# A change to a kernel

A Trainium2 kernel in raw Bass. Each change is traced through the code before it is run; then its result is given, and at the end why.

## The inputs

From the reference program:

~~~python
kernel_name = 'mk_seq_preln_d1_jaxref_r8_7ce3b1'
~~~

The reference program's inputs, by name, type and shape:

~~~text
L0_attn_x: float32 [4, 1024, 128]
L0_attn_Wqkv: float32 [128, 384]
L0_attn_Wout: float32 [128, 128]
L0_ffn_group_centroids: float32 [8, 128]
L0_ffn_expert_centroids: float32 [32, 128]
L0_ffn_bias: float32 [32]
L0_ffn_wg: float32 [32, 128, 256]
L0_ffn_wu: float32 [32, 128, 256]
L0_ffn_wd: float32 [32, 256, 128]
L0_ffn_sg: float32 [128, 256]
L0_ffn_su: float32 [128, 256]
L0_ffn_sd: float32 [256, 128]
~~~

## The kernel

This version passes the check below. Parts that the changes do not touch are left out, as marked.

~~~python
from collections import namedtuple
from contextlib import ExitStack
import concourse.bass as bass
from concourse import mybir
F32 = mybir.dt.float32
F32R = mybir.dt.float32r
BF16 = mybir.dt.bfloat16
U32 = mybir.dt.uint32
ALU = mybir.AluOpType
ACT = mybir.ActivationFunctionType
AX = mybir.AxisListType
P = 128
H, DH, WIN = 16, 8, 64
# ... lines 14 to 19 left out
PEN_ROW = 7 * DH
NU = H // 4
NEG = -1e30
NE, NGR, TOPG, TOPK = 32, 8, 4, 4
EPG = NE // NGR
FF = 256
# ... lines 26 to 29 left out
def constants(N, T):
    import numpy as np
    cap = max(1, int(N / NE * TOPK * 1.25))
    p = np.arange(P)
    theta = (1.0 / np.float32(10000.0) ** (np.arange(HALF, dtype=np.float32) / np.float32(HALF))).astype(np.float32)
    pos = (np.arange(N) % T).astype(np.float32)
    freq = (pos[:, None] * theta[None, :]).astype(np.float32)
    per_tile = lambda a: a.reshape(N // P, P, HALF).transpose(1, 0, 2).reshape(P, -1)
    pen = np.zeros((P, N // P), np.float32)
    pen[PEN_ROW::STRIP, ::T // P] = NEG
    kb = np.arange(P)[None, :]
    qb = np.arange(WIN)[:, None]
    comb = np.zeros((P, P), np.float32)
    comb[:WIN] = np.where((kb > qb) & (kb <= qb + WIN), 0.0, NEG)
    head_rows = np.zeros((P, H), np.float32)
    for part in range(3):
        head_rows[WIN + part * H:WIN + (part + 1) * H] = np.eye(H)
    fields = {
# ... lines 48 to 50 left out
        "ident": np.eye(P),
        "before": (p[:, None] < p[None, :]),
        "maskq": np.where((kb > p[:, None] % WIN) & (kb <= p[:, None] % WIN + WIN), 0.0, NEG),
        "comb": comb,
        "head_rows": head_rows,
        "eye2": np.concatenate([np.eye(P)[:, :WIN], np.eye(P)[:, :WIN]], 1),
        "numbers": np.tile(np.arange(NE), (P, 1)),
        "pair": ((np.arange(N // P)[None, :, None] * P + p[:, None, None]) * TOPK + np.arange(TOPK)).reshape(P, -1),
# ... lines 59 to 64 left out
def block_kernel(nc, x, w_qkv, w_out, group_c, expert_c, bias, w_g, w_u, w_d, s_g, s_u, s_d, const, out, where, cap):
    BT, T, D = x.shape
    N = BT * T
    NT = N // P
    NSLOT = NE * cap
    ST = cap // P
    SPAN = P + WIN
    ROW = D + 1
# ... lines 73 to 79 stand in the diff
    slots_d = nc.dram_tensor("expert_slots", [NSLOT, ROW], F32, kind="Internal").ap()
    pairs_d = nc.dram_tensor("pair_results", [N * TOPK, D], F32, kind="Internal").ap()
    slots_v = slots_d.rearrange("(e p j) c -> e p (j c)", p=P, j=ST)
    pairs_v = pairs_d.rearrange("(t p k) d -> t p (k d)", p=P, k=TOPK)
    with ExitStack() as ctx:
        def sb(name, shape, dt=F32):
            return ctx.enter_context(nc.sbuf_tensor(name, shape, dt))
        def sem(name):
            return ctx.enter_context(nc.semaphore(name))
        bank = [ctx.enter_context(nc.psum_tensor(f"bank{i}", [P, 512], F32)) for i in range(8)]
        x_all = sb("x_all", [P, NT, D])
        xfT_all = sb("xfT_all", [P, N])
        gates = sb("gates", [P, NT, TOPK])
        cst = sb("cst", [P, const.shape[1]])
        def field(name):
            at, n = where[name]
            return cst[:, at:at + n]
        cos = field("cos").rearrange("p (t i) -> p t i", i=HALF)
        sin = field("sin").rearrange("p (t i) -> p t i", i=HALF)
        pen = field("pen")
        ident = field("ident")
        numbers = field("numbers")
        pair = field("pair").rearrange("p (t k) -> p t k", k=TOPK)
        wqkv = sb("wqkv", [P, 3 * D])
        wout = sb("wout", [P, D])
        ident_b = sb("ident_b", [P, P], BF16)
        before_b = sb("before_b", [P, P], BF16)
        ones_b = sb("ones_b", [P, P], BF16)
        maskq_b = sb("maskq_b", [P, P], BF16)
        comb_st = sb("comb_st", [P, H, P], BF16)
        comb_mv = sb("comb_mv", [P, 2, P], BF16)
        cent = sb("cent", [NGR + NE, D])
        cent_sq = sb("cent_sq", [NGR + NE, D])
        cent_n = sb("cent_n", [NGR + NE, 4])
        centT = sb("centT", [P, NGR + NE])
# ... lines 115 to 123 left out
        xn = sb("xn", [P, 2, D])
        xnT = sb("xnT", [P, 2, P])
        ra = sb("ra", [P, 2 * D])
        rb = sb("rb", [P, 2 * D])
        rr = sb("rr", [P, 2, 2 * D])
        r1 = sb("r1", [P, 2 * D])
        qk = sb("qk", [P, 2, 2, H, 8, DH], BF16)
        qT = sb("qT", [P, 2, NG, P], BF16)
        kT = sb("kT", [P, 2, NG, SPAN], BF16)
        v_cur = sb("v_cur", [P, 2, H, 32])
        v_mix = sb("v_mix", [P, 2, H, 32])
        mx = sb("mx", [P, 2, H])
        nm = sb("nm", [P, H])
        mp = sb("mp", [P, 2, 3, H], BF16)
        pt = sb("pt", [P, 2, NU, 512])
        pvT = sb("pvT", [P, 2, 512])
        rec = sb("rec", [P, H])
        on = sb("on", [P, 2, D])
        oT = sb("oT", [P, 2, P])
        xfe = sb("xfe", [P, 2, TOPK, ROW])
        xfT = sb("xfT", [P, 2, P])
        sc = sb("sc", [P, NGR + NE])
# ... lines 146 to 149 left out
        geq = sb("geq", [P, NGR, TOPG])
        gsel = sb("gsel", [P, NGR])
        gpen = sb("gpen", [P, NGR])
        em8 = sb("em8", [P, 8])
        ei8 = sb("ei8", [P, 8], U32)
        ed4 = sb("ed4", [P, 2, TOPK])
        ex4 = sb("ex4", [P, 2, TOPK])
        exs = sb("exs", [P, 2, 1])
        exr = sb("exr", [P, 1])
        oh = sb("oh", [P, TOPK, NE])
        msel = sb("msel", [P, 2, NE], BF16)
        macc = sb("macc", [P, 2, NE], BF16)
        ohp = sb("ohp", [P, TOPK, NE])
        posk = sb("posk", [P, TOPK])
        keep = sb("keep", [P, TOPK])
        slotf = sb("slotf", [P, TOPK])
        slotf2 = sb("slotf2", [P, TOPK])
        sidx = sb("sidx", [P, 2, TOPK], U32)
        sgw = sb("sgw", [P, FF])
        suw = sb("suw", [P, FF])
        sdw = sb("sdw", [P, 2, D])
        wgu = sb("wgu", [P, 2, 2, FF])
        wdn = sb("wdn", [P, 2, 2, D])
        sact = sb("sact", [P, 2, 2, 512])
        fill = sb("fill", [P, ST, ROW])
        xg = sb("xg", [P, 2, ST, ROW])
        wgu_parts = sb("wgu_parts", [P, 2, 2, 2, FF], F32R)
        xgT_parts = sb("xgT_parts", [P, 2, 2, cap], F32R)
        hact = sb("hact", [P, 2, 2, cap])
# ... lines 179 to 187 stand in the diff
        xfT_done xfT_evac xfT_kept router_done sc_ready route gate_exp gate_done sel_ready acc_ready pos_done
        pos_read slots slot_ready sh_gu sh_act sh_mul sh_down sh_added
        xgT_done xgT_hi xgT_lo wgu_hi wgu_lo gu_done h_act h_mul down_done y_evac ypair_ready yidx_ready comb_step stored""".split()
        S = namedtuple("Semaphores", names)(*[sem(n) for n in names])
        dispatched = [sem(f"dispatched{b}") for b in range(2)]
        wgu_arrived = [sem(f"wgu_arrived{b}") for b in range(2)]
# ... lines 194 to 200 stand in the diff
        def hold(eng):
            eng.nop(nofuse=True)
        def attention_steps(eng, step):
            FIRST = 6
            LAST = FIRST + (NT - 1 - FIRST) // 2 * 2
            def straight(tau):
                step(tau, *[tile_of((tau - k) // 2, (tau - k) % 2) if 0 <= tau - k < NT else None
                            for k in range(-1, 5)])
            for tau in range(-1, FIRST):
                straight(tau)
            with eng.Fori(0, (LAST - FIRST) // 2) as i:
# ... lines 212 to 214 left out
            for tau in range(LAST, NT + 4):
                straight(tau)
        def lagged_steps(eng, step, count, ahead):
# ... lines 218 to 224 left out
            with eng.Fori(0, (LAST - FIRST) // 2) as i:
# ... lines 226 to 229 left out
        def shared_steps(step, start, end):
            for m in range(start, end + 1):
                step(tile_of(m // 2, m % 2) if m < end else None,
                     tile_of((m - 1) // 2, (m - 1) % 2) if m > start else None)
        block = ctx.enter_context(nc.Block())
        @block.sync
# ... lines 236 to 241 stand in the diff
            def load_wdn(e, c):
                sp.dma_start(wdn[:, c], w_d[e].rearrange("(h p) n -> p h n", p=P)).then_inc(wdn_arrived[c], 16)
            def load_slots(e, c):
                sp.dma_start(xg[:, c].rearrange("p j c -> p (j c)"), slots_v[e]).then_inc(xg_arrived[c], 16)
            sp.wait_ge(S.fill_done, 2)
            with sp.Fori(0, NE) as e:
                sp.dma_start(slots_v[e], fill[:, :, :].rearrange("p j c -> p (j c)")).then_inc(S.filled, 16)
            sp.wait_ge(S.zero_done, 1)
            with sp.Fori(0, NT) as t:
                sp.dma_start(pairs_v[t], rload[:, 0].rearrange("p k d -> p (k d)")).then_inc(S.zeroed, 16)
# ... lines 252 to 254 left out
            for b in range(2):
                sp.wait_ge(dispatched[b], 16 * TOPK * (NT // 2))
            for e in range(2):
                load_slots(e, e)
            def reload(e, c):
                sp.wait_ge(S.xgT_done, 2 * (e - 1))
                sp.wait_ge(S.ypair_ready, e - 1)
                load_slots(e, c)
                sp.wait_ge(S.wgu_lo, e - 1)
                load_wgu(e, c)
            def reload_down(e, c):
                sp.wait_ge(S.down_done, e - 1)
                load_wdn(e, c)
            reload(2, 0)
            with sp.Fori(0, (NE - 4) // 2) as i:
# ... lines 270 to 272 left out
            reload(NE - 1, 1)
            reload_down(NE - 2, 0)
            reload_down(NE - 1, 1)
# ... lines 276 to 292 stand in the diff
            pool.wait_ge(S.cent_sum, 1)
            pool.wait_ge(S.cent_len, 1)
            g.tensor_scalar(cent_n[:, 1:2], cent_n[:, 0:1], 1e-24, None, ALU.max).then_inc(S.cent_len, 1)
            pool.wait_ge(S.cent_len, 2)
            g.tensor_tensor(cent_n[:, 2:3], cent_n[:, 1:2], mhalf[0:NGR + NE, 0:1], ALU.pow).then_inc(S.cent_len, 1)
            def step(tau, tn, tf, tp, ts, tw, tr):
                if tf is not None:
# ... lines 300 to 303 left out
                    g.tensor_tensor(rr[:, b], ra[:, :], rb[:, :], ALU.add).then_inc(S.rope_r, 1)
                if tr is not None:
                    pool.wait_ge(S.xfT_evac, tr.n + 1)
                    hold(pool)
                    g.tensor_copy(xfT_all[:, bass.ts(tr.n, P)], xfT[:, tr.b]).then_inc(S.xfT_kept, 1)
                if tw is not None or tn is not None:
# ... lines 310 to 315 left out
                    if isinstance(tau, int) and tau == -1:
                        pool.wait_ge(S.cent_len, 1)
                    g.tensor_tensor(pout[:, c, lo:hi], pin[:, c, lo:hi], mhalf[:, lo:hi], ALU.pow)\
                     .then_inc(S.pow_done, 1)
                if tf is not None:
                    pool.wait_ge(S.split_mid, 2 * tf.n + 2)
                    r = r1[:, :].rearrange("p (w h d) -> p w h d", w=2, h=H)
                    g.tensor_tensor(qk[:, tf.b, 0, :, 2, :], r[:, 0], qk[:, tf.b, 0, :, 4, :], ALU.subtract)\
                     .then_inc(S.split_lo, 1)
                    g.tensor_tensor(qk[:, tf.b, 1, :, 6, :], r[:, 1], qk[:, tf.b, 1, :, 4, :], ALU.subtract)\
                     .then_inc(S.split_lo, 1)
                if tw is not None:
                    wait(pool, dispatched[tw.b], 16 * TOPK * tw.half)
                    hold(pool)
                    g.tensor_copy(xfe[:, tw.b, :, D:ROW], pair[:, bass.ds(tw.n, 1), :].rearrange("p o k -> p k o"))\
                     .then_inc(S.xfe_id, 1)
                if tr is not None:
                    if isinstance(tr.n, int) and tr.n == 0:
                        pool.wait_ge(S.filled, 16 * NE)
# ... lines 335 to 339 left out
                    for k in range(TOPK):
                        g.indirect_dma_start(
                            out=slots_d, out_offset=bass.IndirectOffsetOnAxis(ap=sidx[:, tr.b, k:k + 1], axis=0),
# ... lines 343 to 345 left out
            pool.wait_ge(S.zeroed, 16 * NT)
            with pool.Fori(0, NE // 2) as i:
                for c in range(2):
# ... lines 349 to 352 left out
                    for j in range(ST):
                        g.indirect_dma_start(
                            out=pairs_d, out_offset=bass.IndirectOffsetOnAxis(ap=yidx[:, c, j:j + 1], axis=0),
                            in_=yout[:, c, j, :], in_offset=None, bounds_check=N * TOPK - 1,
                            oob_is_err=False).then_inc(y_sent[c], 16)
        @block.scalar
        def _(act):
# ... lines 360 to 375 stand in the diff
                    wait(act, S.router_done, tr.n - 1)
                    wait(act, S.xfT_kept, tr.n - 1)
                    a.copy(xfT[:, tr.b], bank[4][:, 3 * D:3 * D + P]).then_inc(S.xfT_evac, 1)
                if tf is not None:
                    act.wait_ge(S.xnT_done, tf.n + 1)
                    wait(act, S.qkv_done, tf.n - 1)
                    a.copy(xnT[:, tf.b], bank[3][:, 2 * P:3 * P]).then_inc(S.xnT_evac, 1)
                if tp is not None:
# ... lines 384 to 386 left out
                    a.copy(kT[:, tp.b, :, WIN:SPAN], bank[6][:, :].bitcast(BF16).rearrange("p (g t) -> p g t", g=NG))\
                     .then_inc(S.kT_evac, 1)
                if tr is not None:
                    act.wait_ge(S.xf_ready, tr.n + 1)
                    a.copy(xfe[:, tr.b, 1:TOPK, 0:D], xfe[:, tr.b, 0:1, 0:D].broadcast_to([P, TOPK - 1, D]))\
                     .then_inc(S.xf_copied, 1)
                if tw is not None:
                    act.wait_ge(S.oT_done, tw.n + 1)
                    wait(act, S.wout_done, tw.n - 1)
                    a.copy(oT[:, tw.b], bank[3][:, 0:P]).then_inc(S.oT_evac, 1)
# ... lines 397 to 402 stand in the diff
                               rr[:, tf.b, w * D:(w + 1) * D].rearrange("p (h d) -> p h d", h=H)
                               .unsqueeze(2).broadcast_to([P, H, 3, DH])).then_inc(S.split_hi, 1)
                def exponentials(u):
# ... lines 406 to 420 left out
                if ts is not None:
                    act.wait_ge(S.pv_done, ts.n + 1)
                    wait(act, S.pvT_done, ts.n - 1)
                    a.copy(pvT[:, ts.b], bank[7][:, :]).then_inc(S.pv_evac, 1)
                if tp is not None:
                    act.wait_ge(S.mT_done, tp.n + 1)
                    wait(act, S.p2_scores, NU * (tp.n - 1))
                    a.copy(comb_mv[WIN:WIN + 3 * H, tp.b, :], bank[1][:, :].bitcast(BF16)[0:3 * H, 0:P])\
                     .then_inc(S.mT_evac, 1)
                if tf is not None:
                    b = tf.b
                    v = bank[4][:, 2 * D:3 * D].rearrange("p (h d) -> p h d", h=H)
# ... lines 433 to 435 left out
                    a.copy(v_cur[:, b, :, 0:DH], v).then_inc(S.v_evac, 1)
                    a.copy(v_mix[WIN:P, b, :, 0:DH], v[0:WIN]).then_inc(S.v_evac, 1)
                    if not isinstance(tf.n, int) or tf.n:
                        act.wait_ge(S.v_evac, 2 * tf.n)
                        a.copy(v_mix[0:WIN, b, :, 0:DH], v_cur[WIN:P, 1 - b, :, 0:DH]).then_inc(S.v_prev, 1)
                    wait(act, S.p2_scores, NU * (tf.n - 1))
                    act.wait_ge(S.qkT_done, 2 * tf.n + 1)
                    a.copy(qT[:, b], bank[5][:, :].bitcast(BF16).rearrange("p (g t) -> p g t", g=NG))\
                     .then_inc(S.qT_evac, 1)
            attention_steps(act, step)
            def shared_step(m, _):
                if m is not None:
                    for h in range(2):
                        act.wait_ge(S.sh_gu, 4 * m.n + (2 * h + 1))
                        wait(act, S.sh_down, m.n - 1)
                        a.activation(sact[:, m.b, h], bank[h][:, :], ACT.Silu).then_inc(S.sh_act, 1)
            shared_steps(shared_step, 0, SHARED_EARLY)
            def expert_step(en, e, ed):
# ... lines 454 to 458 left out
                if en is not None:
                    act.wait_ge(wgu_arrived[en.b], 32 * (en.half + 1))
                    wait(act, S.gu_done, 8 * (en.n - 1))
                    a.copy(wgu_parts[:, en.b, 0], wgu[:, en.b]).then_inc(S.wgu_hi, 1)
# ... lines 463 to 465 left out
                if ed is not None:
                    act.wait_ge(S.down_done, ed.n + 1)
                    wait(act, y_sent[ed.b], 16 * ST * ed.half)
                    a.copy(yout[:, ed.b, 0:4], bank[6][:, :].rearrange("p (j d) -> p j d", d=D))\
                     .then_inc(S.y_evac, 1)
                    a.copy(yout[:, ed.b, 4:ST], bank[7][:, 0:D].rearrange("p (j d) -> p j d", d=D))\
# ... lines 472 to 475 left out
            shared_steps(shared_step, SHARED_EARLY, N // 512)
            with act.Fori(0, NT // 2) as i:
                act.wait_ge(S.comb_step, 2 * TOPK * (i + 1))
                act.dma_start(out_v[:, bass.ds(2 * i, 2), :], x_all[:, bass.ds(2 * i, 2), :]).then_inc(S.stored, 16)
            act.wait_ge(S.stored, 16 * NT // 2)
# ... lines 481 to 492 stand in the diff
                    bk = bank[u % 2]
                    wait(pe, S.p1_reduced, NU * tp.n + (u - 1) if not isinstance(tp.n, int) or tp.n else u - 1)
                    if u == 1:
                        wait(pe, S.mT_evac, tp.n)
                    mm(bk[:, :].rearrange("p (c j) -> p c j", c=4), ident_b[:, :],
                       maskq_b[:, :].unsqueeze(1).broadcast_to([P, 4, P]), start=True, stop=False,
                       skip_group_check=True)
                    rows = slice(STRIP * s, STRIP * (s + 1))
                    for hb in range(2):
                        for c in range(4):
                            last = mm(bk[hb * WIN:(hb + 1) * WIN, c * P:(c + 1) * P],
                                      qT[rows, tp.b, g4 + c, hb * WIN:(hb + 1) * WIN],
                                      kT[rows, tp.b, g4 + c, hb * WIN:hb * WIN + P], start=False, stop=(c == 3),
                                      skip_group_check=True)
                    last.then_inc(S.p1_scores, 1)
                def second_scores(u):
                    s, g4 = u % NS, u // NS * 4
                    bk = bank[2 + u % 2]
                    wait(pe, S.exp_done, NU * ts.n + (u - 1) if not isinstance(ts.n, int) or ts.n else u - 1)
                    for c in range(4):
                        mm(bk[:, c * P:(c + 1) * P], comb_st[0:WIN + 3 * H, NS * (g4 + c) + s, :],
                           comb_mv[0:WIN + 3 * H, ts.b, :], start=(c == 0), stop=False, skip_group_check=True)
                    rows = slice(STRIP * s, STRIP * (s + 1))
                    for c in range(4):
                        for hb in range(2):
                            at = c * P + hb * WIN
                            last = mm(bk[:, at:at + WIN], kT[rows, ts.b, g4 + c, hb * WIN:hb * WIN + P],
                                      qT[rows, ts.b, g4 + c, hb * WIN:(hb + 1) * WIN], start=False,
                                      stop=(c == 3 and hb == 1), skip_group_check=True)
                    last.then_inc(S.p2_scores, 1)
                def weighted_values(u):
                    pe.wait_ge(S.exp_done, NU * ts.n + (u + 1))
                    for c in range(4):
                        h = NS * (u // NS * 4 + c) + u % NS
                        for hb in range(2):
                            vals = (v_cur if hb else v_mix)[:, ts.b, h, :]
                            at = c * P + hb * WIN
                            to = h // 4 * P + hb * WIN
                            last = mm(bank[7][32 * (h % 4):32 * (h % 4 + 1), to:to + WIN], vals,
                                      pt[:, ts.b, u, at:at + WIN], start=True, stop=True)
                    return last
                def transposed_parts(t, w):
# ... lines 535 to 537 left out
                    for gg in range(NG):
                        last = nc.tensor.transpose(
                            bank[5 + w][:, :].bitcast(BF16)[:, gg * P:(gg + 1) * P],
                            qk[:, t.b, w, NS * gg:NS * (gg + 1)].rearrange("p h c d -> p (h c d)"),
                            ident_b[:, :])
                    last.then_inc(S.qkT_done, 1)
                if tr is not None:
                    pe.wait_ge(S.xf_ready, tr.n + 1)
                    pe.wait_ge(S.v_evac, min(2 * (tr.n + 4), 2 * NT) if isinstance(tr.n, int) else 2 * (tr.n + 4))
                    nc.tensor.transpose(bank[4][:, 3 * D:3 * D + P], xfe[:, tr.b, 0, 0:D], ident[:, :])\
                      .then_inc(S.xfT_done, 1)
                if tf is not None:
                    pe.wait_ge(S.xn_ready, tf.n + 1)
                    wait(pe, S.exp_done, NU * (tf.n - 2))
                    nc.tensor.transpose(bank[3][:, 2 * P:3 * P], xn[:, tf.b], ident[:, :]).then_inc(S.xnT_done, 1)
# ... lines 553 to 555 left out
                if tr is not None:
                    pe.wait_ge(S.xfT_evac, tr.n + 1)
                    pe.wait_ge(S.pv_evac, min(tr.n + 2, NT) if isinstance(tr.n, int) else tr.n + 2)
                    mm(bank[7][:, 0:NGR + NE], xfT[:, tr.b], centT[:, :], start=True, stop=True)\
                      .then_inc(S.router_done, 1)
                if tf is not None:
                    pe.wait_ge(S.xnT_evac, tf.n + 1)
                    wait(pe, S.v_evac, 2 * tf.n)
# ... lines 564 to 569 stand in the diff
                    wait(pe, S.k_prev, tp.n)
                    first_scores(0)
                if tw is not None:
                    pe.wait_ge(S.onorm, tw.n + 1)
                    if tf is not None:
                        pe.wait_ge(S.xnT_evac, tf.n + 1)
                    nc.tensor.transpose(bank[3][:, 0:P], on[:, tw.b], ident[:, :]).then_inc(S.oT_done, 1)
# ... lines 577 to 596 left out
                if tr is not None:
                    pe.wait_ge(S.sel_ready, tr.n + 1)
                    wait(pe, S.acc_ready, tr.n)
                    pe.wait_ge(S.kT_evac, min(tr.n + 4, NT) if isinstance(tr.n, int) else tr.n + 4)
                    wait(pe, S.pos_read, tr.n)
                    mm(bank[6][:, P:P + NE], before_b[:, :], msel[:, tr.b], start=True, stop=False)
                    mm(bank[6][:, P:P + NE], ones_b[:, :], macc[:, tr.b], start=False, stop=True)\
# ... lines 604 to 613 left out
                if tp is not None:
# ... lines 615 to 617 left out
                    nc.tensor.transpose(bank[1][:, :].bitcast(BF16)[0:3 * H, 0:P],
# ... lines 619 to 630 left out
            pe.wait_ge(S.w_loaded, 16 * 3)
            pe.wait_ge(S.mT_evac, NT)
            pe.wait_ge(S.v_evac, 2 * NT)
            pe.wait_ge(S.pos_read, NT)
            pe.wait_ge(S.xfT_kept, NT)
            pe.wait_ge(S.x1_ready, NT)
            def shared_step(m, md):
                if m is not None:
                    for h in range(2):
                        cols = slice(h * P, (h + 1) * P)
                        wait(pe, S.sh_act, 2 * m.n + (h - 1) if not isinstance(m.n, int) or m.n else 0)
                        mm(bank[h][:, :], sgw[:, cols], xfT_all[:, bass.ts(m.n, 512)], start=True, stop=True)\
                          .then_inc(S.sh_gu, 1)
                        wait(pe, S.sh_mul, 2 * m.n + (h - 1) if not isinstance(m.n, int) or m.n else 0)
                        mm(bank[2 + h][:, :], suw[:, cols], xfT_all[:, bass.ts(m.n, 512)], start=True, stop=True)\
                          .then_inc(S.sh_gu, 1)
                if md is not None:
                    pe.wait_ge(S.sh_mul, 2 * md.n + 2)
                    wait(pe, S.sh_added, md.n - 1)
                    for j in range(4):
                        for h in range(2):
                            last = mm(bank[4 + md.b][:, j * D:(j + 1) * D], sact[:, md.b, h, j * P:(j + 1) * P],
                                      sdw[:, h, :], start=(h == 0), stop=(h == 1))
                    last.then_inc(S.sh_down, 1)
            shared_steps(shared_step, 0, SHARED_EARLY)
            pe.wait_ge(S.sh_added, SHARED_EARLY)
            def expert_step(en, e, ed):
                def gate_up(ch):
                    for h in range(2):
                        for w in range(2):
                            wait(pe, (S.h_act, S.h_mul)[w],
                                 4 * e.n + (2 * ch + h - 1) if not isinstance(e.n, int) or e.n else 2 * ch + h - 1)
# ... lines 663 to 668 left out
                if en is not None:
                    pe.wait_ge(xg_arrived[en.b], 16 * (en.half + 1))
                    wait(pe, S.xgT_lo, 2 * en.n)
                    for j in range(ST):
                        tt = nc.tensor.transpose(bank[j // 4][:, j % 4 * P:(j % 4 + 1) * P], xg[:, en.b, j, 0:D],
                                                 ident[:, :])
# ... lines 675 to 681 left out
                if ed is not None:
# ... lines 683 to 685 left out
                    for j in range(ST):
                        for h in range(2):
                            last = mm(bank[6 + j // 4][:, j % 4 * D:(j % 4 + 1) * D],
# ... lines 689 to 693 left out
            lagged_steps(pe, expert_step, NE, True)
            pe.wait_ge(S.h_act, 4 * NE)
            pe.wait_ge(S.h_mul, 4 * NE)
            shared_steps(shared_step, SHARED_EARLY, N // 512)
# ... lines 698 to 735 stand in the diff
                    s, g4 = u % NS, u // NS * 4
                    dve.wait_ge(S.p1_scores, NU * tp.n + (u + 1))
                    v.tensor_reduce(m[:, g4:g4 + 4, s], bank[u % 2][:, :].rearrange("p (c j) -> p c j", c=4),
                                    AX.X, ALU.max).then_inc(S.p1_reduced, 1)
                R = 12
                by_group = lambda ap: ap.rearrange("p (g e) -> p g e", g=NGR)
                row = lambda t: x_all[:, bass.ds(t.n, 1), :].rearrange("p o d -> p (o d)")
                pv = bank[2][:, :].rearrange("p (h d) -> p h d", h=H)
                def weight_sums():
                    dve.wait_ge(S.pvT_done, tw.n + 1)
                    wait(dve, S.onorm, tw.n)
                    v.reciprocal(rec[:, :], pv[:, :, DH]).then_inc(S.recip, 1)
                def over_sums():
                    dve.wait_ge(S.recip, tw.n + 1)
                    wait(dve, S.oT_done, tw.n - 1)
                    v.tensor_tensor(on[:, tw.b].rearrange("p (h d) -> p h d", h=H), pv[:, :, 0:DH],
                                    rec[:, :].unsqueeze(2).broadcast_to([P, H, DH]), ALU.mult).then_inc(S.onorm, 1)
                def add_attention():
                    dve.wait_ge(S.wout_done, tw.n + 1)
                    v.tensor_tensor(row(tw), row(tw), bank[3][:, P:2 * P], ALU.add).then_inc(S.x1_ready, 1)
# ... lines 756 to 763 left out
                def second_var():
                    dve.wait_ge(S.ln2, 6 * tw.n + 2)
                    v.tensor_scalar(pin[:, tw.b, 1:2], mv2[:, tw.b, 1:2], EPS, None, ALU.add).then_inc(S.ln2, 1)
# ... lines 767 to 769 left out
                def length_b():
                    dve.wait_ge(S.ln2, 6 * tw.n + 4)
                    v.tensor_scalar(ve[:, 1:2], ve[:, 0:1], mv2[:, tw.b, 1:2], float(D), ALU.mult, ALU.mult)\
# ... lines 773 to 776 left out
                def second_norm():
                    dve.wait_ge(S.pow_done, tau + 2)
                    wait(dve, dispatched[tw.b], 16 * TOPK * tw.half)
                    wait(dve, S.xfT_done, tw.n - 1)
                    v.tensor_scalar(xfe[:, tw.b, 0, 0:D], row(tw),
                                    mv2[:, tw.b, 0:1], pout[:, tw.b, 1:2], ALU.subtract, ALU.mult)\
                     .then_inc(S.xf_ready, 1)
                def first_stats():
                    if isinstance(tn.n, int) and tn.n == 4:
                        dve.wait_ge(S.x_loaded, 16)
# ... lines 787 to 791 left out
                def first_var():
                    dve.wait_ge(S.ln1, 3 * tn.n + 2)
                    v.tensor_scalar(pin[:, tn.b, 0:1], mv1[:, tn.b, 1:2], EPS, None, ALU.add).then_inc(S.ln1, 1)
                def first_norm():
                    dve.wait_ge(S.pow_done, tau + 2)
                    wait(dve, S.xnT_done, tn.n - 1)
                    v.tensor_scalar(xn[:, tn.b], row(tn), mv1[:, tn.b, 0:1], pout[:, tn.b, 0:1], ALU.subtract,
                                    ALU.mult).then_inc(S.xn_ready, 1)
                def rotate(part):
# ... lines 801 to 803 left out
                    stn = sin[:, bass.ds(tf.n, 1), :].broadcast_to([P, 2 * H, HALF])
                    if part == 0:
                        dve.wait_ge(S.qkv_done, tf.n + 1)
                        wait(dve, S.rope_r, tf.n)
                        v.tensor_tensor(ra[:, :].rearrange("p (m i) -> p m i", i=HALF),
                                        bank[4][:, 0:2 * D].rearrange("p (m i) -> p m i", i=HALF), ct,
                                        ALU.mult).then_inc(S.rope_ab, 1)
                    elif part == 1:
                        v.scalar_tensor_tensor(zb[:, :, 0], z[:, :, 1], -1.0, stn, ALU.mult, ALU.mult)\
                         .then_inc(S.rope_ab, 1)
                    else:
                        v.tensor_tensor(zb[:, :, 1], z[:, :, 0], stn, ALU.mult).then_inc(S.rope_ab, 1)
                def rest():
                    dve.wait_ge(S.split_hi, 2 * tf.n + 2)
                    wait(dve, S.split_lo, 2 * tf.n)
                    v.tensor_tensor(r1[:, :].rearrange("p (m d) -> p m d", d=DH),
                                    rr[:, tf.b].rearrange("p (m d) -> p m d", d=DH),
                                    qk[:, tf.b, :, :, 0, :].rearrange("p w h d -> p (w h) d"), ALU.subtract)\
                     .then_inc(S.split_rest, 1)
                def middle(w):
                    dve.wait_ge(S.split_rest, tf.n + 1)
                    src = r1[:, w * D:(w + 1) * D].rearrange("p (h d) -> p h d", h=H)
                    v.tensor_copy(qk[:, tf.b, w, :, (Q_MID, K_MID)[w], :],
                                  src.unsqueeze(2).broadcast_to([P, H, 2, DH])).then_inc(S.split_mid, 1)
                def earlier_keys():
                    if not isinstance(tp.n, int) or tp.n:
                        dve.wait_ge(S.kT_evac, tp.n)
                        wait(dve, S.p2_scores, NU * (tp.n - 1))
                        v.tensor_scalar(kT[:, tp.b, :, 0:WIN], kT[:, 1 - tp.b, :, P:SPAN],
                                        pen[:, bass.ds(tp.n, 1)], None, ALU.add).then_inc(S.k_prev, 1)
# ... lines 834 to 839 left out
                def minus_hi():
                    dve.wait_ge(S.p1_reduced, NU * tp.n + NU)
                    wait(dve, S.mT_done, tp.n - 1)
                    v.tensor_scalar(mp[:, tp.b, 0], mx[:, tp.b], -1.0, None, ALU.mult).then_inc(S.negm, 1)
                def minus_rest():
                    dve.wait_ge(S.negm, 4 * tp.n + 1)
                    v.scalar_tensor_tensor(nm[:, :], mx[:, tp.b], -1.0, mp[:, tp.b, 0], ALU.mult,
# ... lines 847 to 853 left out
                def scores():
                    dve.wait_ge(S.router_done, tr.n + 1)
                    v.tensor_scalar(sc[:, :], bank[7][:, 0:NGR + NE], pout[:, tr.b, 2:3], None, ALU.mult)\
# ... lines 857 to 862 stand in the diff
                    dve.wait_ge(S.route, R * tr.n + 2)
                    hold(dve)
                    v.max_index(gi8[:, :], gm8[:, :], sc[:, 0:NGR]).then_inc(S.route, 1)
                def groups_c():
                    dve.wait_ge(S.route, R * tr.n + 3)
                    v.tensor_tensor(geq[:, :, :], numbers[:, 0:NGR].unsqueeze(2).broadcast_to([P, NGR, TOPG]),
                                    gi8[:, 0:TOPG].unsqueeze(1).broadcast_to([P, NGR, TOPG]), ALU.is_equal)\
                     .then_inc(S.route, 1)
                def groups_d():
                    dve.wait_ge(S.route, R * tr.n + 4)
                    v.tensor_reduce(gsel[:, :], geq[:, :, :], AX.X, ALU.add).then_inc(S.route, 1)
                def masked_a():
                    dve.wait_ge(S.route, R * tr.n + 5)
                    v.tensor_scalar(gpen[:, :], gsel[:, :], 1e9, -1e9, ALU.mult, ALU.add).then_inc(S.route, 1)
                    v.tensor_tensor(by_group(es2[:, :]), by_group(es[:, :]),
                                    gsel[:, :].unsqueeze(2).broadcast_to([P, NGR, EPG]), ALU.mult)\
                     .then_inc(S.route, 1)
                def masked_b():
                    dve.wait_ge(S.route, R * tr.n + 7)
                    v.tensor_tensor(by_group(es[:, :]), by_group(es2[:, :]),
                                    gpen[:, :].unsqueeze(2).broadcast_to([P, NGR, EPG]), ALU.add)\
# ... lines 884 to 888 left out
                def experts_b():
# ... lines 890 to 892 left out
                    v.tensor_scalar(ed4[:, tr.b], em8[:, 0:TOPK], em8[:, 0:1], None, ALU.subtract)\
                     .then_inc(S.route, 1)
                    v.max_index(ei8[:, :], em8[:, :], es[:, :]).then_inc(S.route, 1)
                def marks_a():
                    dve.wait_ge(S.route, R * tr.n + 11)
                    v.tensor_tensor(oh[:, :, :], numbers.unsqueeze(1).broadcast_to([P, TOPK, NE]),
                                    ei8[:, 0:TOPK].unsqueeze(2).broadcast_to([P, TOPK, NE]), ALU.is_equal)\
                     .then_inc(S.route, 1)
                def marks_b():
                    dve.wait_ge(S.route, R * tr.n + 12)
                    wait(dve, S.pos_done, tr.n - 1)
                    with nc.allow_low_precision("marks are 0 or 1"):
                        v.tensor_reduce(msel[:, tr.b], oh[:, :, :].rearrange("p k e -> p e k"), AX.X, ALU.add)\
                         .then_inc(S.sel_ready, 1)
                def totals():
                    dve.wait_ge(S.pos_done, tr.n + 1)
                    v.tensor_tensor(macc[:, 1 - tr.b], macc[:, tr.b], msel[:, tr.b], ALU.add).then_inc(S.acc_ready, 1)
                def positions_a():
                    dve.wait_ge(S.pos_done, tr.n + 1)
                    v.tensor_tensor(ohp[:, :, :], oh[:, :, :],
                                    bank[6][:, P:P + NE].unsqueeze(1).broadcast_to([P, TOPK, NE]), ALU.mult)\
                     .then_inc(S.pos_read, 1)
                def positions_b():
                    dve.wait_ge(S.pos_read, tr.n + 1)
                    v.tensor_reduce(posk[:, :], ohp[:, :, :], AX.X, ALU.add).then_inc(S.slots, 1)
                def slots_a():
                    dve.wait_ge(S.slots, 4 * tr.n + 1)
                    v.tensor_scalar(keep[:, :], posk[:, :], float(cap), None, ALU.is_lt).then_inc(S.slots, 1)
                    v.scalar_tensor_tensor(slotf[:, :], ei8[:, 0:TOPK], float(cap), posk[:, :], ALU.mult,
                                           ALU.add).then_inc(S.slots, 1)
# ... lines 923 to 926 left out
                def slots_c():
                    dve.wait_ge(S.slots, 4 * tr.n + 4)
                    wait(dve, dispatched[tr.b], 16 * TOPK * tr.half)
                    v.tensor_scalar(sidx[:, tr.b], slotf2[:, :], OOB, None, ALU.add).then_inc(S.slot_ready, 1)
# ... lines 931 to 933 left out
                def gates_b():
                    dve.wait_ge(S.gate_done, 2 * tr.n + 1)
                    v.scalar_tensor_tensor(gates[:, bass.ds(tr.n, 1), :].rearrange("p o k -> p (o k)"), ex4[:, tr.b],
                                           exr[:, :], keep[:, :], ALU.mult, ALU.mult).then_inc(S.gate_done, 1)
# ... lines 938 to 982 left out
                at(tp, minus_lo)
                at(tn, first_norm)
                at(tw, second_norm)
# ... lines 986 to 991 stand in the diff
                    for h in range(2):
                        dve.wait_ge(S.sh_act, 2 * m.n + (h + 1))
                        dve.wait_ge(S.sh_gu, 4 * m.n + (2 * h + 2))
                        v.tensor_tensor(sact[:, m.b, h], sact[:, m.b, h], bank[2 + h][:, :], ALU.mult)\
                         .then_inc(S.sh_mul, 1)
                if md is not None:
                    dve.wait_ge(S.sh_down, md.n + 1)
                    xs = x_all[:, bass.ds(4 * md.n, 4), :]
# ... lines 1000 to 1005 stand in the diff
                        dve.wait_ge(S.h_act, 4 * e.n + (2 * ch + h + 1))
                        dve.wait_ge(S.gu_done, 8 * e.n + (4 * ch + 2 * h + 2))
                        hs = hact[:, e.b, h, ch * CH:(ch + 1) * CH]
                        v.tensor_tensor(hs, hs, bank[4 + h][:, 0:CH], ALU.mult).then_inc(S.h_mul, 1)
# ... lines 1010 to 1013 left out
                if en is not None:
                    dve.wait_ge(xg_arrived[en.b], 16 * (en.half + 1))
                    wait(dve, S.yidx_ready, en.n - 1)
                    v.tensor_copy(ypair[:, en.b], xg[:, en.b, :, D]).then_inc(S.ypair_ready, 1)
# ... lines 1018 to 1029 left out
                if en is not None:
                    dve.wait_ge(S.wgu_hi, en.n + 1)
                    v.tensor_tensor(wgu_parts[:, en.b, 1], wgu[:, en.b], wgu_parts[:, en.b, 0].bitcast(F32),
                                    ALU.subtract).then_inc(S.wgu_lo, 1)
# ... lines 1034 to 1054 stand in the diff
    import numpy as _np
    import concourse.bacc as _bacc
    from concourse import mybir as _mybir
    from concourse.bass_utils import run_bass_kernel_spmd as _run
# ... lines 1059 to 1072 left out
~~~

## The check

Each version is built for the chip and then run in the instruction-level simulator with its race detector on. The run must end, and the outputs must be finite and agree with the reference within bounds. A version can fail by a data race, a semaphore race, a deadlock, NaN or inf, wrong values, a read of memory that it has not written, or a refusal by the build. The simulator fills memory that was never written with NaN and refuses most reads of bytes that still belong to an earlier tile.

## Change 1, to the kernel above

~~~diff
--- before.py
+++ after.py
@@ -73,7 +73,9 @@
     OOB = float(1 << 20)
     QK_SCALE = float(DH) ** -0.5
     CH = cap // 2
-    SHARED_EARLY = N // 1024
+    SHARED_EARLY = 2
+    NR = 8
+    COMB_EARLY = 4 * (N // 512 - SHARED_EARLY - 2)
     assert D == P and cap % P == 0 and NT % 2 == 0 and H * DH == D
     x_v = x.rearrange("b (t p) d -> p (b t) d", p=P)
     out_v = out.rearrange("b (t p) d -> p (b t) d", p=P)
@@ -179,9 +181,9 @@
         yout = sb("yout", [P, 2, ST, D])
         ypair = sb("ypair", [P, 2, ST])
         yidx = sb("yidx", [P, 2, ST], U32)
-        rload = sb("rload", [P, 4, TOPK, D])
-        names = """const_loaded x_first x_loaded attn_w_loaded w_loaded cent_loaded fill_done zero_done filled zeroed
-        cent_sum cent_len cent_unit centT_done centT_evac casts
+        rload = sb("rload", [P, NR, TOPK, D])
+        names = """const_loaded x_first x_loaded wqkv_loaded attn_w_loaded w_loaded cent_loaded fill_done zero_done filled zeroed
+        cent_sum cent_len cent_unit centT_done centT_evac casts comb_cast fills
         ln1 ln2 pow_done xn_ready xnT_done xnT_evac qkv_done rope_ab rope_r v_evac
         v_prev split_hi split_rest split_mid split_lo qkT_done qT_evac kT_evac k_prev p1_scores p1_reduced negm mT_done mT_evac
         p2_scores exp_done pv_done pv_evac pvT_done recip onorm oT_done oT_evac wout_done x1_ready xf_ready xf_copied xfe_id
@@ -194,7 +196,7 @@
         wdn_arrived = [sem(f"wdn_arrived{b}") for b in range(2)]
         xg_arrived = [sem(f"xg_arrived{b}") for b in range(2)]
         y_sent = [sem(f"y_sent{b}") for b in range(2)]
-        r_arrived = [sem(f"r_arrived{b}") for b in range(4)]
+        r_arrived = [sem(f"r_arrived{b}") for b in range(NR // 2)]
         def wait(eng, s, value):
             if not (isinstance(value, int) and value < 1):
                 eng.wait_ge(s, value)
@@ -236,6 +238,11 @@
         def _(sp):
             sp.dma_start(cst[:, :], const).then_inc(S.const_loaded, 16)
             sp.dma_start(x_all[:, 0:4, :], x_v[:, 0:4, :]).then_inc(S.x_first, 16)
+            sp.wait_ge(S.wqkv_loaded, 16)
+            sp.dma_start(x_all[:, 4:NT, :], x_v[:, 4:NT, :]).then_inc(S.x_loaded, 16)
+            sp.dma_start(sgw[:, :], s_g).then_inc(S.w_loaded, 16)
+            sp.dma_start(suw[:, :], s_u).then_inc(S.w_loaded, 16)
+            sp.dma_start(sdw[:, :, :], s_d.rearrange("(c p) n -> p c n", c=2)).then_inc(S.w_loaded, 16)
             def load_wgu(e, c):
                 sp.dma_start(wgu[:, c, 0], w_g[e]).then_inc(wgu_arrived[c], 16)
                 sp.dma_start(wgu[:, c, 1], w_u[e]).then_inc(wgu_arrived[c], 16)
@@ -276,17 +283,27 @@
             for b in range(2):
                 sp.wait_ge(y_sent[b], 16 * ST * (NE // 2))
             sp.wait_ge(S.zeroed, 16 * NT)
-            for c in range(4):
-                sp.dma_start(rload[:, c].rearrange("p k d -> p (k d)"), pairs_v[c]).then_inc(r_arrived[c], 16)
-            with sp.Fori(0, NT // 4 - 1) as i:
-                for c in range(4):
-                    sp.wait_ge(S.comb_step, 4 * TOPK * i + TOPK * (c // 2 * 2 + 2) - (1 - c % 2))
-                    sp.dma_start(rload[:, c].rearrange("p k d -> p (k d)"), pairs_v[4 * i + (c + 4)])\
-                      .then_inc(r_arrived[c], 16)
+            pairs_in = pairs_d.rearrange("(t p k) d -> p t (k d)", p=P, k=TOPK)
+            def load_results(q, c):
+                sp.dma_start(rload[:, 2 * c:2 * c + 2].rearrange("p t k d -> p t (k d)"),
+                             pairs_in[:, bass.ds(2 * q, 2), :]).then_inc(r_arrived[c], 16)
+            for c in range(NR // 2):
+                load_results(c, c)
+            with sp.Fori(0, NT // NR - 1) as i:
+                for c in range(NR // 2):
+                    sp.wait_ge(S.comb_step, NR * TOPK * i + 2 * TOPK * (c + 1))
+                    load_results((NR // 2) * i + (NR // 2 + c), c)
         @block.gpsimd
         def _(pool):
             g = nc.gpsimd
             g.memset(mhalf[:, :], -0.5).then_inc(S.cent_len, 1)
+            g.memset(qk[:, :, :, :, :, :], 0.0).then_inc(S.fills, 1)
+            g.memset(v_cur[:, :, :, :], 0.0).then_inc(S.fills, 1)
+            g.memset(v_mix[:, :, :, :], 0.0).then_inc(S.fills, 1)
+            pool.wait_ge(S.fills, 3)
+            g.memset(qk[:, :, 0, :, 7, 0:1], 1.0).then_inc(S.fills, 1)
+            g.memset(v_cur[:, :, :, DH:DH + 1], 1.0).then_inc(S.fills, 1)
+            g.memset(v_mix[:, :, :, DH:DH + 1], 1.0).then_inc(S.fills, 1)
             g.memset(fill[:, :, 0:D], 0.0).then_inc(S.fill_done, 1)
             g.memset(fill[:, :, D:ROW], OOB).then_inc(S.fill_done, 1)
             g.memset(rload[:, 0], 0.0).then_inc(S.zero_done, 1)
@@ -360,16 +377,16 @@
             a = nc.scalar
             act.dma_start(cent[0:NGR, :], group_c).then_inc(S.cent_loaded, 16)
             act.dma_start(cent[NGR:NGR + NE, :], expert_c).then_inc(S.cent_loaded, 16)
-            act.dma_start(wqkv[:, :], w_qkv).then_inc(S.attn_w_loaded, 16)
+            act.dma_start(wqkv[:, :], w_qkv).then_inc(S.wqkv_loaded, 16)
             act.dma_start(wout[:, :], w_out).then_inc(S.attn_w_loaded, 16)
             act.dma_start(bias_b[:, :], bias.rearrange("(o e) -> o e", o=1).broadcast_to([P, NE]))\
                .then_inc(S.attn_w_loaded, 16)
-            act.dma_start(x_all[:, 4:NT, :], x_v[:, 4:NT, :]).then_inc(S.x_loaded, 16)
-            act.dma_start(sgw[:, :], s_g).then_inc(S.w_loaded, 16)
-            act.dma_start(suw[:, :], s_u).then_inc(S.w_loaded, 16)
-            act.dma_start(sdw[:, :, :], s_d.rearrange("(c p) n -> p c n", c=2)).then_inc(S.w_loaded, 16)
             act.wait_ge(S.cent_loaded, 32)
             a.activation(cent_sq[:, :], cent[:, :], ACT.Square, accum_out=cent_n[:, 0:1]).then_inc(S.cent_sum, 1)
+            act.wait_ge(S.const_loaded, 16)
+            a.copy(comb_st[0:WIN], field("comb")[0:WIN].unsqueeze(1).broadcast_to([WIN, H, P])).then_inc(S.comb_cast, 1)
+            a.copy(comb_st[WIN:WIN + 3 * H], field("head_rows")[WIN:WIN + 3 * H].unsqueeze(2)
+                   .broadcast_to([3 * H, H, P])).then_inc(S.comb_cast, 1)
             def step(tau, tn, tf, tp, ts, tw, tr):
                 if tr is not None:
                     act.wait_ge(S.xfT_done, tr.n + 1)
@@ -397,6 +414,8 @@
                 def high_parts(w):
                     if tf is not None:
                         act.wait_ge(S.rope_r, tf.n + 1)
+                        if isinstance(tf.n, int) and tf.n == 0:
+                            act.wait_ge(S.fills, 6)
                         wait(act, S.qkT_done, 2 * (tf.n - 1))
                         wait(act, S.split_lo, 2 * (tf.n - 1))
                         a.copy(qk[:, tf.b, w, :, (Q_HI, K_HI)[w], :],
@@ -481,12 +500,9 @@
         @block.tensor
         def _(pe):
             mm = nc.tensor.matmul
-            pe.wait_ge(S.casts, 15)
-            pe.wait_ge(S.cent_unit, 1)
-            nc.tensor.transpose(bank[0][:, 0:NGR + NE], cent_sq[:, :], ident[0:NGR + NE, 0:NGR + NE])\
-              .then_inc(S.centT_done, 1)
-            pe.wait_ge(S.attn_w_loaded, 16 * 3)
-            pe.wait_ge(S.centT_evac, 1)
+            pe.wait_ge(S.casts, 7)
+            pe.wait_ge(S.wqkv_loaded, 16)
+            pe.wait_ge(S.attn_w_loaded, 16 * 2)
             def step(tau, tn, tf, tp, ts, tw, tr):
                 def first_scores(u):
                     s, g4 = u % NS, u // NS * 4
@@ -564,6 +580,13 @@
                     if tr is not None:
                         pe.wait_ge(S.xfT_evac, tr.n + 1)
                     mm(bank[4][:, 0:3 * D], xnT[:, tf.b], wqkv[:, :], start=True, stop=True).then_inc(S.qkv_done, 1)
+                    if isinstance(tf.n, int) and tf.n == 0:
+                        pe.wait_ge(S.cent_unit, 1)
+                        nc.tensor.transpose(bank[0][:, 0:NGR + NE], cent_sq[:, :], ident[0:NGR + NE, 0:NGR + NE])\
+                          .then_inc(S.centT_done, 1)
+                        pe.wait_ge(S.fills, 6)
+                        pe.wait_ge(S.comb_cast, 2)
+                        pe.wait_ge(S.centT_evac, 1)
                 if tp is not None:
                     pe.wait_ge(S.qT_evac, tp.n + 1)
                     pe.wait_ge(S.kT_evac, tp.n + 1)
@@ -698,38 +721,19 @@
         @block.vector
         def _(dve):
             v = nc.vector
-            fills = [
-                v.memset(qk[:, :, :, :, :, :], 0.0),
-                v.memset(v_cur[:, :, :, :], 0.0),
-                v.memset(v_mix[:, :, :, :], 0.0),
-                v.memset(ones_b[:, :], 1.0),
-                v.memset(macc[:, 0], 0.0),
-            ]
-            for ins in fills:
-                ins.then_inc(S.casts, 1)
-            dve.wait_ge(S.casts, 3)
-            v.memset(qk[:, :, 0, :, 7, 0:1], 1.0).then_inc(S.casts, 1)
-            v.memset(v_cur[:, :, :, DH:DH + 1], 1.0).then_inc(S.casts, 1)
-            v.memset(v_mix[:, :, :, DH:DH + 1], 1.0).then_inc(S.casts, 1)
+            v.memset(ones_b[:, :], 1.0).then_inc(S.casts, 1)
+            v.memset(macc[:, 0], 0.0).then_inc(S.casts, 1)
             dve.wait_ge(S.const_loaded, 16)
             casts = [
                 v.tensor_copy(ident_b[:, :], ident),
                 v.tensor_copy(before_b[:, :], field("before")),
                 v.tensor_copy(maskq_b[:, :], field("maskq")),
-                v.tensor_copy(comb_st[0:WIN], field("comb")[0:WIN].unsqueeze(1).broadcast_to([WIN, H, P])),
-                v.tensor_copy(comb_st[WIN:WIN + 3 * H],
-                              field("head_rows")[WIN:WIN + 3 * H].unsqueeze(2).broadcast_to([3 * H, H, P])),
                 v.tensor_copy(comb_mv[0:WIN], field("eye2")[0:WIN].unsqueeze(1).broadcast_to([WIN, 2, P])),
                 v.tensor_copy(kT[:, 0, :, 0:WIN], pen[:, 0:1].unsqueeze(2).broadcast_to([P, NG, WIN])),
             ]
             for ins in casts:
                 ins.then_inc(S.casts, 1)
-            dve.wait_ge(S.cent_len, 3)
-            v.tensor_scalar(cent_sq[:, :], cent[:, :], cent_n[:, 2:3], None, ALU.mult).then_inc(S.cent_unit, 1)
-            dve.wait_ge(S.centT_done, 1)
-            v.tensor_copy(centT[:, :], bank[0][:, 0:NGR + NE]).then_inc(S.centT_evac, 1)
             dve.wait_ge(S.x_first, 16)
-            dve.wait_ge(S.attn_w_loaded, 16 * 3)
             def step(tau, tn, tf, tp, ts, tw, tr):
                 def maxima(u):
                     m = mx[:, tp.b].rearrange("p (g s) -> p g s", s=NS)
@@ -857,6 +861,8 @@
                      .then_inc(S.sc_ready, 1)
                 def groups_a():
                     dve.wait_ge(S.sc_ready, tr.n + 1)
+                    if isinstance(tr.n, int) and tr.n == 0:
+                        dve.wait_ge(S.attn_w_loaded, 16 * 2)
                     v.tensor_tensor(es[:, :], sc[:, NGR:NGR + NE], bias_b[:, :], ALU.add).then_inc(S.route, 1)
                     v.max(gm8[:, :], sc[:, 0:NGR]).then_inc(S.route, 1)
                 def groups_b():
@@ -986,6 +992,11 @@
                 at(tr, slots_c)
                 at(tr, gates_a)
                 at(tr, gates_b)
+                if isinstance(tau, int) and tau == 0:
+                    dve.wait_ge(S.cent_len, 3)
+                    v.tensor_scalar(cent_sq[:, :], cent[:, :], cent_n[:, 2:3], None, ALU.mult).then_inc(S.cent_unit, 1)
+                    dve.wait_ge(S.centT_done, 1)
+                    v.tensor_copy(centT[:, :], bank[0][:, 0:NGR + NE]).then_inc(S.centT_evac, 1)
             attention_steps(dve, step)
             def shared_step(m, md):
                 if m is not None:
@@ -1000,6 +1011,17 @@
                     v.tensor_tensor(xs, xs, bank[4 + md.b][:, :].rearrange("p (t d) -> p t d", d=D), ALU.add)\
                      .then_inc(S.sh_added, 1)
             shared_steps(shared_step, 0, SHARED_EARLY)
+            def combine(q, c, turn):
+                dve.wait_ge(r_arrived[c], 16 * (turn + 1))
+                for k in range(TOPK):
+                    for h in range(2):
+                        t = 2 * q + h
+                        xt = x_all[:, bass.ds(t, 1), :].rearrange("p o d -> p (o d)")
+                        if k:
+                            dve.wait_ge(S.comb_step, 2 * TOPK * q + (2 * k - 1 + h))
+                        gk = gates[:, bass.ds(t, 1), k:k + 1].rearrange("p o k -> p (o k)")
+                        v.scalar_tensor_tensor(xt, rload[:, 2 * c + h, k], gk, xt, ALU.mult, ALU.add)\
+                         .then_inc(S.comb_step, 1)
             def expert_step(en, e, ed):
                 def times_up(ch):
                     for h in range(2):
@@ -1034,21 +1056,20 @@
                 if e is not None:
                     times_up(1)
             lagged_steps(dve, expert_step, NE, True)
-            shared_steps(shared_step, SHARED_EARLY, N // 512)
+            def shared_and_combine(m, md):
+                shared_step(m, md)
+                if md is not None and md.n > SHARED_EARLY and md.n < N // 512 - 1:
+                    q = 2 * (md.n - SHARED_EARLY - 1)
+                    dve.wait_ge(S.sh_added, md.n)
+                    combine(q, q % (NR // 2), q // (NR // 2))
+                    combine(q + 1, (q + 1) % (NR // 2), (q + 1) // (NR // 2))
+            shared_steps(shared_and_combine, SHARED_EARLY, N // 512)
             dve.wait_ge(S.sh_added, N // 512)
-            with dve.Fori(0, NT // 4) as i:
-                for pair_c in ((0, 1), (2, 3)):
-                    for c in pair_c:
-                        dve.wait_ge(r_arrived[c], 16 * (i + 1))
-                    for k in range(TOPK):
-                        for c in pair_c:
-                            t = 4 * i + c
-                            xt = x_all[:, bass.ds(t, 1), :].rearrange("p o d -> p (o d)")
-                            if k:
-                                dve.wait_ge(S.comb_step, 4 * TOPK * i + (TOPK * pair_c[0] + 2 * k - 1 + c % 2))
-                            gk = gates[:, bass.ds(t, 1), k:k + 1].rearrange("p o k -> p (o k)")
-                            v.scalar_tensor_tensor(xt, rload[:, c, k], gk, xt, ALU.mult, ALU.add)\
-                             .then_inc(S.comb_step, 1)
+            for q in range(COMB_EARLY // 2, NR):
+                combine(q, q % (NR // 2), q // (NR // 2))
+            with dve.Fori(0, NT // NR - 2) as i:
+                for c in range(NR // 2):
+                    combine((NR // 2) * i + (NR + c), c, i + 2)
 _INS = ["L0_attn_x", "L0_attn_Wqkv", "L0_attn_Wout", "L0_ffn_group_centroids", "L0_ffn_expert_centroids",
         "L0_ffn_bias", "L0_ffn_wg", "L0_ffn_wu", "L0_ffn_wd", "L0_ffn_sg", "L0_ffn_su", "L0_ffn_sd"]
 def kernel(**inputs):
~~~

### Trace

1. The hunks, in order.
 - Constants: `SHARED_EARLY` becomes 2, `NR` = 8 and `COMB_EARLY` appear.
 - Allocation: `rload` grows to 8 tiles. New semaphores are `wqkv_loaded`, `comb_cast` and `fills`. `r_arrived` still has four members.
 - SP: takes over the loads of `x_all[:, 4:NT]`, `sgw`, `suw`, `sdw` behind `wqkv_loaded`. Result loads now carry two tiles each.
 - Pool: six memsets of `qk`, `v_cur`, `v_mix`.
 - ACT: loses those loads, gains two casts into `comb_st`, and waits for `fills` in `high_parts`.
 - PE: the prologue waits `casts` 7. The centroid transpose into bank 0 moves behind the first qkv matmul.
 - DVE: shorter prologue, bias wait in `groups_a`, centroid work at the end of tau 0, new `combine`, partly interleaved with late shared steps.

2. Sizes. `yout[:, ed.b, 4:ST]` takes D columns of bank 7, so ST = 5 and cap = 640, which gives N = 4096, NT = 32 and N // 512 = 8. `COMB_EARLY` = 4·(8−2−2) = 16. `rload` goes from 8 KiB to 16 KiB per partition. The printed buffers add up to roughly 182 KiB against about 208 KiB usable in the Trainium skill's "SBUF — State Buffer". The unprinted ones cannot be counted, but the neighbours suggest small tiles.

3. Does `casts` still add up? Old: 5 + 3 + 7 = 15. New: two memsets plus five copies = 7, and PE waits 7. The five copies follow `const_loaded`, so PE's `ident` reads are covered too.

4. Who writes the padding of `qk`, `v_cur`, `v_mix` before the first use? Pool writes zeros, waits `fills` 3, writes ones, and reaches 6. The first other writer of `qk` is ACT's `high_parts` at tf.n = 0, behind `fills` 6. DVE's `rest` waits `split_hi`, and Pool's own subtraction waits `split_mid`, so both follow. ACT's `v_cur` copy at tau 0 comes late in its step, and the `qkT_done` wait right after it needs both `split_hi` increments from this same step. The calls of `high_parts` must therefore come earlier in ACT's order than that wait. Their exact line is left out, but the printed run from the v copies onward holds none. PE waits `fills` 6 itself before any `qk` transpose. Tile 0 never writes `v_mix[0:WIN]` from a previous tile, so the Pool zeros stand and are ordered.

5. Is `comb_st` ready? ACT waits `const_loaded`, writes rows 0–63, then 64–111 (start partition 64), both SBUF to SBUF bf16. PE waits `comb_cast` 2 at tau 0. The first reader is `second_scores` with ts = tau − 2, at tau 2. `comb_mv[0:WIN]` remains with DVE under `casts`, and ACT's `mT_evac` writes rows 64 up, disjoint.

6. Can the moved centroid work deadlock? At tau 0 the tiles are tn = 1, tf = 0, the rest None. PE issues `qkv_done` 1, then waits `cent_unit` 1. DVE reaches its block after the rest of its tau 0 step, whose needs are:
 - `qkv_done` 1, already issued by PE.
 - `split_hi` 2 from ACT, which needs `rope_r` 1, `fills` 6 and the xnT evacuation, with `qkT_done` guarded at −2.
 - `pow_done` 2 from Pool, which needs DVE's own statistics.
 - `xnT_done` for `first_norm`: tn.n − 1 = 0, dropped.

 None needs PE past its wait. ACT's wait for `qkT_done` 1 comes after it has given `split_hi`. DVE then waits `cent_len` 3: Pool raises this before its first step, after ACT's `cent_sum`. DVE increments `cent_unit`, PE transposes, DVE copies, PE resumes. No cycle.

7. Memory there: `cent_sq` is first ACT's Square output. `cent_sum` → Pool → `cent_len` 3 orders DVE's overwrite, and the same chain covers `cent` through `cent_loaded` 32. Bank 0 is next used by `first_scores(0)` at tau 1, after `centT_evac` 1, so no bank conflict. `centT` is first read at tr = 0, tau 4.

8. Removed waits. DVE's `attn_w_loaded` 48 protected `bias_b`; the reader in `groups_a` now waits 32 at tr.n = 0, the full total of the two remaining DMAs. PE waits `wqkv_loaded` 16 and `attn_w_loaded` 32 for `wqkv` and `wout`. DVE still waits `x_loaded` at tn.n = 4. PE still waits `w_loaded` 48. The SP wait on `wqkv_loaded` depends only on an ACT DMA with nothing in front of it.

9. Shared steps. Early runs m = 0, 1; PE then waits `sh_added` 2, and banks 4 and 5 are free. Late runs m = 2..7 with slot m % 2. At m = 2, `sh_act` ≥ 3 is met by the earlier total of 4, and ACT's `sact` slot 0 waits `sh_down` 1. Starting at an even m keeps the parity.

10. Do the combines cover each tile once? md.n = 3, 4, 5, 6 give q = 0,1 / 2,3 / 4,5 / 6,7, tiles 0–15. `range(8, 8)` is empty. The Fori makes 32//8 − 2 = 2 trips: q = 8..11, then 12..15, tiles 16–31. Slot c = q % 4, turns 0, 1, then 2, 3.

11. Are the x rows complete? At md.n = 3 the wait `sh_added` ≥ 3 covers tiles 0–11 for q 0, 1. At md.n = 6, ≥ 6 covers 0–23 for tiles 12–15. Later ones follow `sh_added` 8. Within `combine`, before (k,h) the wait is 8q + 2k − 1 + h. (k−1,h) is instruction number 2k − 1 + h of that q, exactly complete: q = 0, k = 1, h = 1 waits 2; q = 15, k = 3, h = 1 waits 126.

12. SP reload: trip i, slot c waits 32i + 8(c+1). For i = 0, c = 0 that is 8, q = 0 finished; it loads q = 4. Last: i = 2, c = 3 waits 96, q = 11 finished, loads q = 15. Only one DMA per `r_arrived[c]` is then in flight, as the Trainium skill's "DMA: Bandwidth & Descriptors" asks for a semaphore shared across transfers. The zero DMA out of `rload[:, 0]` is closed by the kept `zeroed` wait, and the scattered results by `y_sent`.

13. Do stalls inside the late shared loop matter? DVE waits on `r_arrived`, which needs `y_sent`, whose DVE, ACT and PE producers all precede the late shared steps. ACT stores tiles 2i, 2i+1 at 8(i+1), matching q = i, and its queue reaches this after its shared steps, which do not depend on stores.

14. Weighing: nothing found stays open. The riskiest new access is ACT's and PE's use of the Pool-filled `qk` and `v_mix`, closed by `act.wait_ge(S.fills, 6)` and `pe.wait_ge(S.fills, 6)`. Next is the early combine on `x_all`, closed by `dve.wait_ge(S.sh_added, md.n)`. The remaining doubt lies in left-out lines. The forecast is a pass.

Verdict before the run: it passes the check (chance of passing: 86 in 100).

### Result

The version passed the check.

## Why change 1 passed

A near version failed with a semaphore race:

~~~text
SemaphoreRace: SP (I-55) waits for semaphore $103 attn_w_loaded >= 16, which can be met by Activation (I-737) (incremented it to 16) and also by Activation (I-739) (incremented it to 48): on hardware the wait may pass after either.
~~~

From that version to this one:

~~~diff
--- before.py
+++ after.py
@@ -183,5 +183,5 @@
         yidx = sb("yidx", [P, 2, ST], U32)
         rload = sb("rload", [P, NR, TOPK, D])
-        names = """const_loaded x_first x_loaded attn_w_loaded w_loaded cent_loaded fill_done zero_done filled zeroed
+        names = """const_loaded x_first x_loaded wqkv_loaded attn_w_loaded w_loaded cent_loaded fill_done zero_done filled zeroed
         cent_sum cent_len cent_unit centT_done centT_evac casts comb_cast fills
         ln1 ln2 pow_done xn_ready xnT_done xnT_evac qkv_done rope_ab rope_r v_evac
@@ -239,5 +239,5 @@
             sp.dma_start(cst[:, :], const).then_inc(S.const_loaded, 16)
             sp.dma_start(x_all[:, 0:4, :], x_v[:, 0:4, :]).then_inc(S.x_first, 16)
-            sp.wait_ge(S.attn_w_loaded, 16)
+            sp.wait_ge(S.wqkv_loaded, 16)
             sp.dma_start(x_all[:, 4:NT, :], x_v[:, 4:NT, :]).then_inc(S.x_loaded, 16)
             sp.dma_start(sgw[:, :], s_g).then_inc(S.w_loaded, 16)
@@ -378,5 +378,5 @@
             act.dma_start(cent[0:NGR, :], group_c).then_inc(S.cent_loaded, 16)
             act.dma_start(cent[NGR:NGR + NE, :], expert_c).then_inc(S.cent_loaded, 16)
-            act.dma_start(wqkv[:, :], w_qkv).then_inc(S.attn_w_loaded, 16)
+            act.dma_start(wqkv[:, :], w_qkv).then_inc(S.wqkv_loaded, 16)
             act.dma_start(wout[:, :], w_out).then_inc(S.attn_w_loaded, 16)
             act.dma_start(bias_b[:, :], bias.rearrange("(o e) -> o e", o=1).broadcast_to([P, NE]))\
@@ -502,5 +502,6 @@
             mm = nc.tensor.matmul
             pe.wait_ge(S.casts, 7)
-            pe.wait_ge(S.attn_w_loaded, 16 * 3)
+            pe.wait_ge(S.wqkv_loaded, 16)
+            pe.wait_ge(S.attn_w_loaded, 16 * 2)
             def step(tau, tn, tf, tp, ts, tw, tr):
                 def first_scores(u):
@@ -862,5 +863,5 @@
                     dve.wait_ge(S.sc_ready, tr.n + 1)
                     if isinstance(tr.n, int) and tr.n == 0:
-                        dve.wait_ge(S.attn_w_loaded, 16 * 3)
+                        dve.wait_ge(S.attn_w_loaded, 16 * 2)
                     v.tensor_tensor(es[:, :], sc[:, NGR:NGR + NE], bias_b[:, :], ALU.add).then_inc(S.route, 1)
                     v.max(gm8[:, :], sc[:, 0:NGR]).then_inc(S.route, 1)
~~~

The easiest place to break was the new wait that delays SP's bulk load. SP must see that the `wqkv` load is finished while ACT has already issued the `wout` and `bias_b` loads behind it.

The near version counted all three on `attn_w_loaded`, a total of 48, and SP waited for 16. The message says that this wait can be met by Activation I-737, which took the semaphore to 16, and also by Activation I-739, which took it to 48. Likely these are the `wqkv` and `bias_b` loads. The checker rejects such a wait when the later increment is ordered neither after the wait nor after the increments that the wait counted.

This version moves the first load to `.then_inc(S.wqkv_loaded, 16)`, and SP runs `sp.wait_ge(S.wqkv_loaded, 16)`. That semaphore has one producer, and 16 is its total. PE adds the same wait. PE and DVE wait `S.attn_w_loaded, 16 * 2`, the total of the two remaining loads.

That the wait can be met by either increment comes from the message. The Trainium skill's "DMA: Bandwidth & Descriptors" supports it: completion is not FIFO per issuing engine, and increments of DMAs in flight on one semaphore mix. In the near version the SP wait only paced loads into other buffers, while PE and DVE waited 48, so wrong data on a chip is not shown by the code; not run.

The trace in hindsight. The forecast was right. Step 8 decided it, but only in part: it matched `wqkv_loaded` 16 and `attn_w_loaded` 32 to their totals without asking why one wait for 16 on a shared count of 48 would race.

Step 8 is false in "an ACT DMA with nothing in front of it": two centroid `dma_start` calls stand in front, with no wait among them.

The counts hold on recount: `casts` 2 + 5 = 7, `fills` 3 + 3 = 6, combine waits 2 and 126, reload waits 8 to 96, early q 0 to 7.

Step 4 placed the `high_parts` calls, whose lines are left out, by inference, and step 2 left unprinted buffers out of its sum. The pass settles both: no deadlock in the simulator, and enough space.

To carry over. When a change adds a wait for the first of several DMAs that share a semaphore, compare the waited value with the total that can be in flight; a partial value needs its own semaphore unless each increment it does not count is ordered after the wait or after the increments it counts, and when one is split off, every other wait for the old total must be lowered to the new total.
